# A change to a kernel

A Trainium2 kernel in raw Bass. Each change is traced through the code before it is run; then its result is given, and at the end why.

## The inputs

From the reference program:

~~~python
kernel_name = 'mk_seq_postln_d1_jaxref_r8_6acab3'
~~~

The reference program's inputs, by name, type and shape:

~~~text
L0_attn_x: float32 [4, 1024, 128]
L0_attn_W1: float32 [128, 128]
L0_attn_b1: float32 [128]
L0_attn_W2: float32 [128, 128]
L0_attn_b2: float32 [128]
L0_attn_W3: float32 [128, 128]
L0_attn_b3: float32 [128]
L0_attn_W4: float32 [128, 128]
L0_attn_b4: float32 [128]
L0_ffn_gate_w: float32 [64, 128]
L0_ffn_gate_bias: float32 [64]
L0_ffn_We_gate: float32 [64, 128, 64]
L0_ffn_We_up: float32 [64, 128, 64]
L0_ffn_We_down: float32 [64, 64, 128]
L0_ffn_Ws_gate: float32 [128, 64]
L0_ffn_Ws_up: float32 [128, 64]
L0_ffn_Ws_down: float32 [64, 128]
~~~

## The kernel

This version passes the check below. Parts that the changes do not touch are left out, as marked.

~~~python
from contextlib import ExitStack
import concourse.bass as bass
from concourse import mybir
F32 = mybir.dt.float32
F32R = mybir.dt.float32r
ALU = mybir.AluOpType
ACT = mybir.ActivationFunctionType
AX = mybir.AxisListType
P = 128
HALF = 512
EPS = 1e-5
ROUTE_SCALE = 2.5
TOP_GROUPS = 4
FAR = 1e30
GONE = -3e38
UNROLL = 4
def block_kernel(nc, x, w_qkvo, b_qkvo, gate_wT, gate_bias, w_pairs, ident_in, w_scratch, out):
    B, S, D = x.shape
    E = gate_wT.shape[1]
    F = P // 2
    GROUPS = 8
    PER_GROUP = E // GROUPS
    NT = S // P
    NH = S // HALF
    TPH = HALF // P
    PAIRS = E // 2
    QP = PAIRS + 1
    STEPS = QP * NH
    SCALE = float(D) ** -0.5
    assert D == P and NH == 2 and E == 64 and w_pairs.shape[0] == QP and PAIRS % UNROLL == 0
    ctx = ExitStack()
    with ctx:
        def sb(name, shape, dt=F32):
            return ctx.enter_context(nc.sbuf_tensor(name, shape, dt))
        ident = sb("ident", [P, P])
        identr = sb("identr", [P, P], F32R)
        w_att = sb("w_att", [P, 4, P])
        wq, wk, wv, wo = (w_att[:, i, :] for i in range(4))
        wq_s = sb("wq_s", [P, P])
        bq_s = sb("bq_s", [P, 1])
# ... lines 41 to 80 left out
        top8 = sb("top8", [P, NT, 8])
        replaced, chosen, w_raw8 = (sb(n, [P, NT, E]) for n in ("replaced", "chosen", "w_raw8"))
        w_sum, w_den, w_inv, w_scale = (sb(n, [P, NT]) for n in ("w_sum", "w_den", "w_inv", "w_scale"))
        w_tok = sb("w_tok", [P, NT, E])
        wT = sb("wT", [E, S])
        w_raw = sb("w_raw", [P, UNROLL, 3 * P])
        shared_hi = sb("shared_hi", [P, 3 * P], F32R)
        shared_lo = sb("shared_lo", [P, 3 * P], F32R)
        gu_hi = sb("gu_hi", [P, UNROLL, 2 * P], F32R)
        gu_lo = sb("gu_lo", [P, UNROLL, 2 * P], F32R)
        dn_hi = sb("dn_hi", [P, 2, P], F32R)
        dn_lo = sb("dn_lo", [P, 2, P], F32R)
        w_spread = sb("w_spread", [P, UNROLL, S])
        act_g = sb("act_g", [P, 2, HALF])
        gated = sb("gated", [P, 2, HALF])
        hid = sb("hid", [P, 2, HALF])
        hid_hi = sb("hid_hi", [P, 2, HALF], F32R)
        hid_lo = sb("hid_lo", [P, 2, HALF], F32R)
        yT = sb("yT", [P, NH, HALF])
        bn2 = sb("bn2", [P, NT, 6])
# ... lines 101 to 104 left out
        ps = ctx.enter_context(nc.psum_tensor("ps", [P, 8, HALF], F32))
        SCORES = (0, 2)
        TURN = (4, 5)
        PV, PROJ = 6, 7
        VALUES = (TURN, (PV, PROJ))
        GATE, UP, SUM = (0, 1), (2, 3), (6, 7)
        PER, FIRST, sem = {}, {}, {}
        def signal(name, per, first=0):
            PER[name], FIRST[name] = per, first
            sem[name] = ctx.enter_context(nc.semaphore(name))
# ... lines 115 to 131 left out
        for k in range(UNROLL):
            signal(f"w_in{k}", 16 * (PAIRS // UNROLL))
            signal(f"spread_in{k}", 32 * (PAIRS // UNROLL))
        signal("out_done", 16 * NH)
        def upto(name, b, k):
            return sem[name], b * PER[name] + k + FIRST[name]
        def sum_bank(b, c):
            return (TURN if isinstance(b, int) and b == B - 1 else SUM)[c]
        def very_first(b, q, pairs=1):
            return is_first(b) and isinstance(q, int) and q < pairs
        def cols(bank, t):
            return ps[:, bank, t * P:(t + 1) * P]
        def tile(m, t):
            return m[:, t * P:(t + 1) * P]
        def half(m, h):
            return m[:, h * HALF:(h + 1) * HALF]
        def split3(to, lhs, rhs, start=True, stop=True):
            nc.tensor.matmul(to, lhs[0], rhs[0], start=start, stop=False)
            nc.tensor.matmul(to, lhs[0], rhs[1], start=False, stop=False)
            return nc.tensor.matmul(to, lhs[1], rhs[0], start=False, stop=stop)
        def hold(engine):
            engine.sem_inc(sem["held"], 1)
        PARTS, LINKS = 22, 27 + 4 * NT
        signal("routing", LINKS)
        block = ctx.enter_context(nc.Block())
        N_CONST = 3
        @block.sync
        def _(sp):
            def load_x(a):
                for h in range(NH):
                    sp.dma_start(x_tok[:, TPH * h:TPH * (h + 1), :], x[a, h * HALF:(h + 1) * HALF, :].rearrange("(t p) d -> p t d", p=P)).then_inc(sem[f"x_in{h}"], 16)
            load_x(0)
            sp.dma_start(bo_row[:, :], b_qkvo[3:4, :].to_broadcast([P, D])).then_inc(sem["const_in"], 16)
            sp.dma_start(gwT[:, :], gate_wT).then_inc(sem["const_in"], 16)
            sp.dma_start(gbias[:, :], gate_bias.to_broadcast([P, E])).then_inc(sem["const_in"], 16)
            sp.dma_start(w_raw[:, 0, :], w_pairs[0, :, :]).then_inc(sem["shared_in"], 16)
            def load_pair(q, slot):
                sp.dma_start(w_raw[:, slot, :], w_pairs[q, :, :]).then_inc(sem[f"w_in{slot}"], 16)
            def load_spread(b, q, slot):
                for k in range(2):
                    row = w_scratch[b, 2 * q - 2 + k, :].rearrange("(o s) -> o s", o=1)
                    sp.dma_start(w_spread[k * F:(k + 1) * F, slot, :], row.to_broadcast([F, S])).then_inc(sem[f"spread_in{slot}"], 16)
            def slot_of(b, q):
                sp.wait_ge(*upto("dn_hi_sb", b, q - UNROLL))
                sp.wait_ge(*upto("gu_lo_sb", b, q - UNROLL))
                sp.wait_ge(*upto("dn_lo_sb", b, q - UNROLL))
                hold(sp)
            def store(b):
                for h in range(NH):
                    sp.wait_ge(*upto("y_sb", b, TPH * (h + 1)))
                    hold(sp)
                    sp.dma_start(out[b, h * HALF:(h + 1) * HALF, :].rearrange("(t p) d -> p t d", p=P),
                                 y_out[:, TPH * h:TPH * (h + 1), :]).then_inc(sem["out_done"], 16)
                sp.wait_ge(*upto("out_done", b, 16 * NH))
                hold(sp)
            def experts(b):
                for q in range(1, UNROLL + 1):
                    if not is_first(b):
                        slot_of(b, q)
                    elif q == UNROLL:
                        sp.wait_ge(sem["shared_hi_sb"], 1)
                        sp.wait_ge(sem["shared_lo_sb"], 1)
                    load_pair(q, q % UNROLL)
                sp.wait_ge(*upto("wT_out", b, 16))
                hold(sp)
                for q in range(1, UNROLL + 1):
                    if not is_first(b):
                        sp.wait_ge(*upto("m2_sb", b, NH * (q - UNROLL)))
                        hold(sp)
                    load_spread(b, q, q % UNROLL)
                def body(i):
                    for k in range(UNROLL):
                        q = UNROLL * i + 1 + k
                        slot_of(b, q)
                        load_pair(q, (k + 1) % UNROLL)
                        sp.wait_ge(*upto("m2_sb", b, NH * (q - UNROLL + 1)))
                        hold(sp)
                        load_spread(b, q, (k + 1) % UNROLL)
                body(1)
                if not is_first(b):
                    store(b - 1)
                with sp.Fori(2, PAIRS // UNROLL) as i:
                    body(i)
            def next_x(a):
                sp.wait_ge(*upto("xT_ps", a - 1, 2))
                hold(sp)
                sp.wait_ge(*upto("xb_sb", a - 1, 1))
                hold(sp)
                load_x(a)
# ... lines 221 to 228 left out
        def _(pe):
            pe.wait_ge(sem["ident_in"], 16)
            def project(a, m):
                pe.wait_ge(*upto("oT_sb", a, m + 1))
                if m:
                    pe.wait_ge(*upto("res_sb", a, 2 * m))
                elif is_third_or_later(a):
                    pe.wait_ge(*upto("y_sb", a - 2, NT))
                for t in range(2):
                    mm = nc.tensor.matmul(cols(PROJ, t), oT[:, m % 2, t * P:(t + 1) * P], wo, start=True, stop=True)
                mm.then_inc(sem["proj_ps"], 1)
            def mix(a, m, part):
                if part == 0:
                    if m == 0 and is_third_or_later(a):
                        pe.wait_ge(*upto("y_sb", a - 2, TPH))
                    if m:
                        pe.wait_ge(*upto("oT_sb", a, m))
                    pe.wait_ge(*upto("pT_lo_sb", a, 4 * (m + 1)))
                for t in range(part * TPH, (part + 1) * TPH):
                    mm = split3(ps[:, PV, 0:2 * P], (v_hi[:, t, :], v_lo[:, t, :]),
                                (pT_hi[:, m % 2, t, :], pT_lo[:, m % 2, t, :]), start=(t == 0), stop=(t == NT - 1))
                if part == 1:
                    mm.then_inc(sem["pv_ps"], 1)
            def down(b, q, slot, c, stop=False):
                if is_first(q):
                    weights = (shared_hi[:, 2 * P:3 * P], shared_lo[:, 2 * P:3 * P])
                else:
                    weights = (dn_hi[:, slot, :], dn_lo[:, slot, :])
                    if c == 0:
                        pe.wait_ge(*upto("dn_hi_sb", b, q))
                        pe.wait_ge(*upto("dn_lo_sb", b, q))
                pe.wait_ge(*upto("hid_lo_sb", b, NH * q + c + 1))
                split3(ps[:, sum_bank(b, c), :], weights, (hid_hi[:, c, :], hid_lo[:, c, :]), start=False, stop=stop).then_inc(sem["dn_ps"], 1)
            def last_down(b, c):
                down(b, PAIRS, PAIRS % 2, c, stop=True)
            def turn_y(b, c):
                pe.wait_ge(*upto("yT_sb", b, c + 1))
                for t in range(TPH):
                    mm = nc.tensor.transpose(cols(sum_bank(b, c), t), yT[:, c, t * P:(t + 1) * P], ident[:, :])
                mm.then_inc(sem["yt_ps"], 1)
            def turn_weights(a):
                pe.wait_ge(*upto("w_ready", a, 1))
                hold(pe)
                for h in range(NH):
                    for t in range(TPH):
                        mm = nc.tensor.transpose(ps[0:E, TURN[h], t * P:(t + 1) * P], w_tok[:, TPH * h + t, :], ident[:, :])
                    mm.then_inc(sem["wT_ps"], 1)
            def turn_x1(a, h):
                pe.wait_ge(*upto("x1_sb", a, TPH * (h + 1)))
                for t in range(TPH):
                    mm = nc.tensor.transpose(cols(TURN[h], t), x1[:, TPH * h + t, :], ident[:, :])
                mm.then_inc(sem["x1T_ps"], 1)
            def logits(a):
                pe.wait_ge(*upto("x1T_sb", a, NH))
                pe.wait_ge(*upto("x1T_lo_sb", a, NH))
                for j in range(NT):
                    mm = nc.tensor.matmul(ps[:, TURN[0], j * E:(j + 1) * E], tile(x1T, j), gwT[:, :], start=True, stop=True)
                mm.then_inc(sem["logit_ps"], 1)
            def attention(a):
                if is_second(a):
                    pe.wait_ge(*upto("pT_lo_sb", 0, 2 * NT))
                elif not is_first(a):
                    pe.wait_ge(*upto("wT_sb", a - 1, 2))
                for h in range(NH):
                    pe.wait_ge(*upto(f"x_in{h}", a, 16))
                    for t in range(TPH):
                        mm = nc.tensor.transpose(cols(TURN[h], t), x_tok[:, TPH * h + t, :], ident[:, :])
                    mm.then_inc(sem["xT_ps"], 1)
                if is_first(a):
                    pe.wait_ge(sem["const_dve"], 5)
                if is_second(a):
                    project(0, NT // 2 - 2)
                    mix(0, NT // 2 - 1, 0)
                    mix(0, NT // 2 - 1, 1)
                for h in range(NH):
                    if is_third_or_later(a):
# ... lines 305 to 308 left out
                    if is_second(a) and h == 0:
                        project(0, NT // 2 - 1)
                        turn_x1(0, 0)
                    if is_third_or_later(a) and h == 1:
                        turn_y(a - 2, 0)
                def values(h):
                    if is_second(a) and h == 0:
                        pe.wait_ge(*upto("res_sb", 0, NT))
                    for t in range(TPH):
                        mm = nc.tensor.matmul(cols(VALUES[is_second(a)][h], t), tile(xT, TPH * h + t), wv, start=True, stop=True)
                    mm.then_inc(sem["v_ps"], 1)
                def scores(j):
                    if j == 0:
                        for n in ("q_hi", "q_lo", "k_hi", "k_lo"):
                            pe.wait_ge(*upto(n, a, 2))
                    if j >= 2:
                        pe.wait_ge(*upto("probs_sb", a, j - 1))
                    for h in range(NH):
                        mm = split3(ps[:, SCORES[j % 2] + h, :], (tile(qT_hi, j), tile(qT_lo, j)), (half(kT_hi, h), half(kT_lo, h)))
                    mm.then_inc(sem["score_ps"], 1)
                def turn_probs(j):
                    pe.wait_ge(*upto("probs_sb", a, j + 1))
                    for h in range(NH):
                        if j == 0:
                            pe.wait_ge(*upto("v_lo_sb", a, h + 1))
                        else:
                            pe.wait_ge(*upto("pT_lo_sb", a, 2 * j - 1 + h))
                        for t in range(TPH):
                            mm = nc.tensor.transpose(cols(TURN[h], t), probs[:, j % 2, (TPH * h + t) * P:(TPH * h + t + 1) * P], ident[:, :])
                        mm.then_inc(sem["pT_ps"], 1)
# ... lines 339 to 357 left out
                        mix(a, j // 2 - 1, j % 2)
                    if j >= 4 and j % 2 == 0:
                        project(a, j // 2 - 2)
            def experts(b, ahead):
                xs = [(x1T_hi[:, b % 2, c * HALF:(c + 1) * HALF], x1T_lo[:, b % 2, c * HALF:(c + 1) * HALF]) for c in range(NH)]
                def gate_up(q, slot, c):
                    if is_first(q):
                        hi, lo = shared_hi, shared_lo
                        if is_first(b):
                            pe.wait_ge(sem["shared_hi_sb"], 1)
                            pe.wait_ge(sem["shared_lo_sb"], 1)
                    else:
                        hi, lo = gu_hi[:, slot, :], gu_lo[:, slot, :]
                        if c == 0:
                            pe.wait_ge(*upto("gu_hi_sb", b, q))
                            pe.wait_ge(*upto("gu_lo_sb", b, q))
                    if not very_first(b, q):
                        pe.wait_ge(*upto("silu_sb", b, NH * q + c - 1))
                        pe.wait_ge(*upto("m1_sb", b, NH * q + c - 1))
                    split3(ps[:, GATE[c], :], (hi[:, 0:P], lo[:, 0:P]), xs[c])
                    split3(ps[:, UP[c], :], (hi[:, P:2 * P], lo[:, P:2 * P]), xs[c]).then_inc(sem["gu_ps"], 1)
                def seed():
                    if ahead:
                        pe.wait_ge(*upto("res_sb", b + 1, NT))
                    else:
                        turn_y(b - 1, 1)
                        pe.wait_ge(*upto("wT_sb", b, 2))
                    for c in range(NH):
                        nc.tensor.matmul(ps[:, sum_bank(b, c), :], identr[:, :], xs[c][0], start=True, stop=False)
                        nc.tensor.matmul(ps[:, sum_bank(b, c), :], identr[:, :], xs[c][1], start=False, stop=False)
                def pair(q, k, between=None):
                    for c in range(NH):
                        gate_up(q, (k + 1) % UNROLL, c)
                    if between:
                        between()
                    for c in range(NH):
                        down(b, q - 1, k % 2, c)
# ... lines 395 to 430 left out
            with pe.Fori(1, B - 1) as b:
                attention(b + 1)
                experts(b, ahead=True)
            experts(B - 1, ahead=False)
            for c in range(NH):
                last_down(B - 1, c)
            for c in range(NH):
                turn_y(B - 1, c)
        @block.scalar
        def _(act):
            act.dma_start(ident[:, :], ident_in).then_inc(sem["ident_in"], 16)
            act.dma_start(w_att[:, :, :], w_qkvo.rearrange("n a b -> a n b")).then_inc(sem["w_att_in"], 16)
            with nc.allow_non_contiguous_dma(reason="four short bias columns"):
                act.dma_start(bias_cols[:, :], b_qkvo.rearrange("n d -> d n")).then_inc(sem["w_att_in"], 16)
            act.wait_ge(sem["w_att_in"], 32)
            act.wait_ge(sem["const_dve"], 5)
            def copy(to, of):
                return nc.scalar.activation(to, of, ACT.Copy)
            def out_turned(a, m):
                act.wait_ge(*upto("pv_ps", a, m + 1))
                if m >= 2:
                    act.wait_ge(*upto("proj_ps", a, m - 1))
                copy(oT[:, m % 2, :], ps[:, PV, 0:2 * P]).then_inc(sem["oT_sb"], 1)
            def attention(a, prepare=None):
                act.wait_ge(*upto("xT_ps", a, 1))
                copy(half(xT, 0), ps[:, TURN[0], :]).then_inc(sem["xT_a"], 1)
                if is_second(a):
                    out_turned(0, NT // 2 - 1)
                for h in range(NH):
                    if is_third_or_later(a):
                        summed(a - 2, h)
                    act.wait_ge(*upto("q_ps", a, h + 1))
                    nc.scalar.activation(half(qT_hi, h), ps[:, SCORES[0] + h, :], ACT.Identity, bias=bq_s[:, 0:1]).then_inc(sem["q_hi"], 1)
                    act.wait_ge(*upto("k_ps", a, h + 1))
                    nc.scalar.activation(half(kT_hi, h), ps[:, SCORES[1] + h, :], ACT.Identity, bias=bias_cols[:, 1:2]).then_inc(sem["k_hi"], 1)
                    if is_second(a) and h == 0:
                        turned_x1(0, 0)
                def values_hi(h):
                    act.wait_ge(*upto("v_ps", a, h + 1))
                    copy(v_hi[:, TPH * h:TPH * (h + 1), :].rearrange("p t d -> p (t d)"), ps[:, VALUES[is_second(a)][h], :]).then_inc(sem["v_hi_sb"], 1)
                def exps(j):
                    act.wait_ge(*upto("max_sb", a, j + 1))
                    if j >= 2:
                        act.wait_ge(*upto("pT_ps", a, 2 * (j - 1)))
                    nc.scalar.activation(probs[:, j % 2, :], ps[:, SCORES[j % 2]:SCORES[j % 2] + 2, :].rearrange("p a b -> p (a b)"),
                                         ACT.Exp, bias=neg_max[:, j:j + 1], accum_out=row_sum[:, j:j + 1]).then_inc(sem["probs_sb"], 1)
                def probs_hi(j):
                    m = j // 2
                    if m >= 2 and j % 2 == 0:
                        act.wait_ge(*upto("pv_ps", a, m - 1))
                    for h in range(NH):
                        act.wait_ge(*upto("pT_ps", a, 2 * j + h + 1))
                        copy(pT_hi[:, m % 2, TPH * h:TPH * (h + 1), (j % 2) * P:(j % 2 + 1) * P],
                             ps[:, TURN[h], :].rearrange("p (t d) -> p t d", d=P)).then_inc(sem["pT_hi_sb"], 1)
# ... lines 485 to 491 left out
                for j in range(NT):
# ... lines 493 to 495 left out
                        out_turned(a, j // 2 - 2)
                    probs_hi(j)
                    if j == 2 and prepare:
                        prepare()
                    if j == 2 and is_first(a):
                        act.wait_ge(sem["shared_in"], 16)
                        copy(shared_hi[:, :], w_raw[:, 0, :]).then_inc(sem["shared_hi_sb"], 1)
                out_turned(a, NT // 2 - 2)
            def turned_x1(a, h):
                act.wait_ge(*upto("x1T_ps", a, h + 1))
                copy(half(x1T, h), ps[:, TURN[h], :]).then_inc(sem["x1T_sb"], 1)
                copy(x1T_hi[:, a % 2, h * HALF:(h + 1) * HALF], ps[:, TURN[h], :]).then_inc(sem["x1T_hi_sb"], 1)
            def exp_logits(a):
                act.wait_ge(*upto("logit_ps", a, 1))
                nc.scalar.activation(exp_neg[:, :, :].rearrange("p t e -> p (t e)"), ps[:, TURN[0], :], ACT.Exp, scale=-1.0).then_inc(sem["exp_sb"], 1)
            def turned_weights(a):
                for h in range(NH):
                    act.wait_ge(*upto("wT_ps", a, h + 1))
                    copy(half(wT, h), ps[0:E, TURN[h], :]).then_inc(sem["wT_sb"], 1)
            def gu_split(b, q, slot, loads):
                act.wait_ge(sem[f"w_in{slot}"], b * PER[f"w_in{slot}"] + 16 * loads)
                if not very_first(b, q, pairs=3):
                    act.wait_ge(*upto("gu_ps", b, NH * (q - 2)))
                copy(gu_hi[:, slot, :], w_raw[:, slot, 0:2 * P]).then_inc(sem["gu_hi_sb"], 1)
            def dn_split(b, q, raw, slot):
                if not very_first(b, q, pairs=3):
                    act.wait_ge(*upto("dn_ps", b, NH * (q - 1)))
                copy(dn_hi[:, slot, :], w_raw[:, raw, 2 * P:3 * P]).then_inc(sem["dn_hi_sb"], 1)
            def prepare(b):
                gu_split(b, 1, 1, 1)
                gu_split(b, 2, 2, 1)
            def summed(b, c):
                act.wait_ge(*upto("dn_ps", b, STEPS - 1 + c))
                copy(yT[:, c, :], ps[:, sum_bank(b, c), :]).then_inc(sem["yT_sb"], 1)
            def experts(b, ahead):
                def silu(q, c):
                    act.wait_ge(*upto("gu_ps", b, NH * q + c + 1))
                    if not very_first(b, q):
                        act.wait_ge(*upto("m1_sb", b, NH * q + c - 1))
                    nc.scalar.activation(act_g[:, c, :], ps[:, GATE[c], :], ACT.Silu).then_inc(sem["silu_sb"], 1)
                def hid_split(q):
                    act.wait_ge(*upto("m2_sb", b, NH * q + 1))
                    if not very_first(b, q):
                        act.wait_ge(*upto("dn_ps", b, NH * q - 1))
                    copy(hid_hi[:, 0, :], hid[:, 0, :]).then_inc(sem["hid_hi_a"], 1)
                def body(i, last=False, beside=False):
                    for k in range(UNROLL):
                        q = UNROLL * i + 1 + k
                        silu(q, 0)
                        if not (last and k >= UNROLL - 2):
                            gu_split(b, q + 2, (k + 3) % UNROLL, i + (1 if k + 2 < UNROLL else 2))
                        dn_split(b, q, (k + 1) % UNROLL, (k + 1) % 2)
                        silu(q, 1)
                        hid_split(q)
                        if ahead and last and k == 0:
                            turned_weights(b + 1)
                        if beside and k == 1:
                            turned_x1(b + 1, 0)
                            turned_x1(b + 1, 1)
                        if beside and k == 2:
                            exp_logits(b + 1)
                silu(0, 0)
                if ahead:
                    if is_first(b):
                        turned_weights(0)
                    out_turned(b + 1, NT // 2 - 1)
                else:
                    summed(b - 1, 0)
                silu(0, 1)
                if not ahead:
                    summed(b - 1, 1)
                hid_split(0)
                bodies = PAIRS // UNROLL
                if ahead:
                    body(0, beside=True)
                with act.Fori(1 if ahead else 0, bodies - 1) as i:
                    body(i)
                body(bodies - 1, last=True)
# ... lines 574 to 584 left out
        def _(gp):
            gp.wait_ge(sem["brow_sb"], 1)
            def power(to, of):
                return nc.gpsimd.tensor_tensor(to, of, minus_half[:, :], ALU.pow)
            def subtract(to, a, hi):
                return nc.gpsimd.tensor_tensor(to, a, hi.bitcast(F32), ALU.subtract)
            def x_and_bias(a):
                for h in range(NH):
                    gp.wait_ge(*upto(f"x_in{h}", a, 16))
                nc.gpsimd.tensor_tensor(x_b[:, :, :], x_tok[:, :, :], b_row[:, :].unsqueeze(1).to_broadcast([P, NT, D]), ALU.add).then_inc(sem["xb_sb"], 1)
            def root(a, h):
                gp.wait_ge(*upto("ve_sb", a, h + 1))
                power(rstd[:, TPH * h:TPH * (h + 1)], var_eps[:, TPH * h:TPH * (h + 1)]).then_inc(sem["rstd_sb"], 1)
            def store_weights(a):
                gp.wait_ge(*upto("wT_sb", a, 2))
                hold(gp)
                gp.dma_start(w_scratch[a, :, :], wT[:, :]).then_inc(sem["wT_out"], 16)
            def root_y(b, h):
                gp.wait_ge(*upto("ve2_sb", b, h + 1))
                power(rstd2[:, TPH * h:TPH * (h + 1)], var_eps2[:, TPH * h:TPH * (h + 1)]).then_inc(sem["rstd2_sb"], 1)
            def gu_split(b, q, slot):
                gp.wait_ge(*upto("gu_hi_sb", b, q))
                subtract(gu_lo[:, slot, :], w_raw[:, slot, 0:2 * P], gu_hi[:, slot, :]).then_inc(sem["gu_lo_sb"], 1)
            def dn_split(b, q, raw, slot):
                gp.wait_ge(*upto("dn_hi_sb", b, q))
                subtract(dn_lo[:, slot, :], w_raw[:, raw, 2 * P:3 * P], dn_hi[:, slot, :]).then_inc(sem["dn_lo_sb"], 1)
            def prepare(b):
                for q in (1, 2):
                    gu_split(b, q, q)
            def experts(b, ahead):
                def hid_split(q, c):
                    gp.wait_ge(*upto(("hid_hi_a", "hid_hi_d")[c], b, q + 1))
                    subtract(hid_lo[:, c, :], hid[:, c, :], hid_hi[:, c, :]).then_inc(sem["hid_lo_sb"], 1)
                hid_split(0, 0)
                hid_split(0, 1)
                if ahead:
                    root(b + 1, 1)
                def body(i, last=False, finish=False):
                    for k in range(UNROLL):
                        q = UNROLL * i + 1 + k
                        if not (last and k >= UNROLL - 2):
                            gu_split(b, q + 2, (k + 3) % UNROLL)
                        dn_split(b, q, (k + 1) % UNROLL, (k + 1) % 2)
                        if finish and k == 0:
                            for h in range(NH):
                                root_y(b - 1, h)
                        hid_split(q, 0)
                        hid_split(q, 1)
                if not ahead:
                    body(0, finish=True)
                with gp.Fori(0 if ahead else 1, PAIRS // UNROLL - 1) as i:
                    body(i)
                body(PAIRS // UNROLL - 1, last=True)
                if ahead:
                    store_weights(b + 1)
            x_and_bias(0)
            gp.wait_ge(sem["shared_hi_sb"], 1)
            subtract(shared_lo[:, :], w_raw[:, 0, :], shared_hi[:, :]).then_inc(sem["shared_lo_sb"], 1)
            root(0, 0)
            root(0, 1)
            x_and_bias(1)
            prepare(0)
            root(1, 0)
            store_weights(0)
# ... lines 649 to 656 left out
            prepare(B - 1)
            experts(B - 1, ahead=False)
            for h in range(NH):
                root_y(B - 1, h)
        @block.vector
        def _(ve):
            v = nc.vector
            v.memset(minus_half[:, :], -0.5).then_inc(sem["y_sb"], 1)
            v.memset(picked[:, :, :], GONE).then_inc(sem["const_dve"], 1)
            ve.wait_ge(sem["ident_in"], 16)
            v.tensor_copy(identr[:, :], ident[:, :]).then_inc(sem["const_dve"], 1)
            ve.wait_ge(sem["w_att_in"], 32)
            v.tensor_scalar(wq_s[:, :], wq, SCALE, None, ALU.mult).then_inc(sem["const_dve"], 1)
            v.tensor_scalar(bq_s[:, :], bias_cols[:, 0:1], SCALE, None, ALU.mult).then_inc(sem["const_dve"], 1)
            v.tensor_copy(bv_spread[:, :], bias_cols[:, 2:3].to_broadcast([P, P])).then_inc(sem["const_dve"], 1)
            def rest(to, of, bias, hi):
                return v.scalar_tensor_tensor(out=to, in0=of, scalar=bias, in1=hi.bitcast(F32), op0=ALU.add, op1=ALU.subtract)
            def residual(a, m):
                two = slice(2 * m, 2 * m + 2)
                ve.wait_ge(*upto("probs_sb", a, 2 * m + 2))
                v.reciprocal(inv_sum[:, two], row_sum[:, two]).then_inc(sem["inv_sb"], 1)
                ve.wait_ge(*upto("inv_sb", a, m + 1))
                ve.wait_ge(*upto("proj_ps", a, m + 1))
                ve.wait_ge(*upto("xb_sb", a, 1))
                for j in (2 * m, 2 * m + 1):
                    v.scalar_tensor_tensor(out=x_res[:, j, :], in0=cols(PROJ, j % 2), scalar=inv_sum[:, j:j + 1],
                                           in1=x_b[:, j, :], op0=ALU.mult, op1=ALU.add).then_inc(sem["res_sb"], 1)
            def moments(a, h):
                quad = slice(TPH * h, TPH * (h + 1))
                for j in range(TPH * h, TPH * (h + 1)):
                    ve.wait_ge(*upto("res_sb", a, j + 1))
                    v.bn_stats(bn[:, j, :], x_res[:, j, :]).then_inc(sem["bn_sb"], 1)
                for j in range(TPH * h, TPH * (h + 1)):
                    ve.wait_ge(*upto("bn_sb", a, j + 1))
                    hold(ve)
                    v.bn_aggr(mv[:, j, :], bn[:, j, :]).then_inc(sem["mv_sb"], 1)
                ve.wait_ge(*upto("mv_sb", a, TPH * (h + 1)))
                v.tensor_scalar(var_eps[:, quad], mv[:, quad, 1], EPS, None, ALU.add).then_inc(sem["ve_sb"], 1)
            def normalise(a, h):
                ve.wait_ge(*upto("rstd_sb", a, h + 1))
                for j in range(TPH * h, TPH * (h + 1)):
                    v.tensor_scalar(x1[:, j, :], x_res[:, j, :], mv[:, j, 0:1], rstd[:, j:j + 1],
                                    ALU.subtract, ALU.mult).then_inc(sem["x1_sb"], 1)
            def moments_y(b, h):
                quad = slice(TPH * h, TPH * (h + 1))
                ve.wait_ge(*upto("yt_ps", b, h + 1))
                for t in range(TPH):
                    v.bn_stats(bn2[:, TPH * h + t, :], cols(sum_bank(b, h), t)).then_inc(sem["bn2_sb"], 1)
                for t in range(TPH):
                    j = TPH * h + t
                    ve.wait_ge(*upto("bn2_sb", b, j + 1))
                    hold(ve)
                    v.bn_aggr(mv2[:, j, :], bn2[:, j, :]).then_inc(sem["mv2_sb"], 1)
                ve.wait_ge(*upto("mv2_sb", b, TPH * (h + 1)))
                v.tensor_scalar(var_eps2[:, quad], mv2[:, quad, 1], EPS, None, ALU.add).then_inc(sem["ve2_sb"], 1)
            def normalise_y(b, h):
                ve.wait_ge(*upto("rstd2_sb", b, h + 1))
                for t in range(TPH):
                    j = TPH * h + t
                    v.tensor_scalar(y_out[:, j, :], cols(sum_bank(b, h), t), mv2[:, j, 0:1], rstd2[:, j:j + 1],
                                    ALU.subtract, ALU.mult).then_inc(sem["y_sb"], 1)
            def attention(a):
                ve.wait_ge(*upto("xT_ps", a, 2))
# ... lines 720 to 735 left out
                def values_lo(h):
                    ve.wait_ge(*upto("v_hi_sb", a, h + 1))
                    v.tensor_tensor(v_lo[:, TPH * h:TPH * (h + 1), :].rearrange("p t d -> p (t d)"), ps[:, VALUES[is_second(a)][h], :],
                                    v_hi[:, TPH * h:TPH * (h + 1), :].rearrange("p t d -> p (t d)").bitcast(F32),
                                    ALU.subtract).then_inc(sem["v_lo_sb"], 1)
                def row_max(j):
                    ve.wait_ge(*upto("score_ps", a, j + 1))
                    v.tensor_reduce(neg_max[:, j:j + 1], ps[:, SCORES[j % 2]:SCORES[j % 2] + 2, :].rearrange("p a b -> p (a b)"),
                                    AX.X, ALU.max, negate=True).then_inc(sem["max_sb"], 1)
                def probs_lo(j):
                    m = j // 2
                    at = slice((j % 2) * P, (j % 2 + 1) * P)
                    for h in range(NH):
                        ve.wait_ge(*upto("pT_hi_sb", a, 2 * j + h + 1))
                        v.tensor_tensor(pT_lo[:, m % 2, TPH * h:TPH * (h + 1), at], ps[:, TURN[h], :].rearrange("p (t d) -> p t d", d=P),
                                        pT_hi[:, m % 2, TPH * h:TPH * (h + 1), at].bitcast(F32), ALU.subtract).then_inc(sem["pT_lo_sb"], 1)
                values_lo(0)
                row_max(0)
# ... lines 754 to 758 left out
                if is_first(a):
                    ve.wait_ge(sem["const_in"], 16 * N_CONST)
                    ve.wait_ge(sem["brow_ps"], 1)
                    v.tensor_tensor(b_row[:, :], cols(PROJ, 0), bo_row[:, :], ALU.add).then_inc(sem["brow_sb"], 1)
# ... lines 763 to 778 left out
            def turned_x1_lo(a, h):
                ve.wait_ge(*upto("x1T_hi_sb", a, h + 1))
                v.tensor_tensor(x1T_lo[:, a % 2, h * HALF:(h + 1) * HALF], ps[:, TURN[h], :],
                                x1T_hi[:, a % 2, h * HALF:(h + 1) * HALF].bitcast(F32), ALU.subtract).then_inc(sem["x1T_lo_sb"], 1)
            class Chain:
                def __init__(self, start):
                    self.start, self.links = start, 0
                def before(self):
                    ve.wait_ge(sem["routing"], self.start + self.links)
                def link(self, instruction):
                    instruction.then_inc(sem["routing"], 1)
                    self.links += 1
            def choose(a, part, chain):
                def flat(m):
                    return m[:, :, :, :].rearrange("p t g e -> p (t g) e")
# ... lines 794 to 849 left out
                elif part == 20:
# ... lines 851 to 853 left out
                    chain.before()
                    step(v.tensor_scalar(w_scale[:, :], w_inv[:, :], ROUTE_SCALE, None, ALU.mult))
                elif part == 21:
                    v.tensor_tensor(w_tok[:, :, :], w_raw8[:, :, :], w_scale[:, :].unsqueeze(2).to_broadcast([P, NT, E]),
                                    ALU.mult).then_inc(sem["w_ready"], 1)
            def experts(b, ahead):
                def hidden(q, c, spread=None, loads=None):
                    n = NH * q + c
                    ve.wait_ge(*upto("silu_sb", b, n + 1))
                    if not very_first(b, q):
                        ve.wait_ge(*upto("m2_sb", b, n - 1))
                    v.tensor_tensor(gated[:, c, :], act_g[:, c, :], ps[:, UP[c], :], ALU.mult).then_inc(sem["m1_sb"], 1)
                    ve.wait_ge(*upto("m1_sb", b, n + 1))
                    if not very_first(b, q):
                        ve.wait_ge(*upto("hid_lo_sb", b, n - 1))
                    if not is_first(q):
                        ve.wait_ge(sem[f"spread_in{spread}"], b * PER[f"spread_in{spread}"] + 32 * loads)
                        m2 = v.tensor_tensor(hid[:, c, :], gated[:, c, :], half(w_spread[:, spread, :], c), ALU.mult)
                    else:
                        m2 = v.tensor_copy(hid[:, c, :], gated[:, c, :])
                    m2.then_inc(sem["m2_sb"], 1)
                    if c == 1:
                        ve.wait_ge(*upto("m2_sb", b, n + 1))
                        if not very_first(b, q):
                            ve.wait_ge(*upto("dn_ps", b, n - 1))
                        v.tensor_copy(hid_hi[:, 1, :], hid[:, 1, :]).then_inc(sem["hid_hi_d"], 1)
                def pair(i, k):
                    for c in range(NH):
                        hidden(UNROLL * i + 1 + k, c, (k + 1) % UNROLL, i + 1)
                bodies = PAIRS // UNROLL
                if ahead:
                    residual(b + 1, NT // 2 - 2)
                hidden(0, 0)
                if ahead:
                    normalise(b + 1, 0)
                    residual(b + 1, NT // 2 - 1)
                else:
                    moments_y(b - 1, 0)
                hidden(0, 1)
# ... lines 893 to 928 left out
            for h in range(NH):
                normalise_y(B - 1, h)
def is_first(n):
    return isinstance(n, int) and n == 0
def is_second(n):
    return isinstance(n, int) and n == 1
def is_third_or_later(n):
    return not (isinstance(n, int) and n < 2)
def kernel(**inputs):
    import numpy as np
    import concourse.bacc as bacc
    from concourse.bass_utils import run_bass_kernel_spmd
    a = {k: np.asarray(v) for k, v in inputs.items()}
    x = np.ascontiguousarray(a["L0_attn_x"])
    B, S, D = x.shape
    E, _, F = a["L0_ffn_We_gate"].shape
    def pairs(routed, shared, axis):
        all_ = np.concatenate([shared[None], np.zeros_like(shared)[None], routed])
        return np.concatenate([all_[0::2], all_[1::2]], axis=axis)
    w_pairs = np.concatenate([
        pairs(a["L0_ffn_We_gate"], a["L0_ffn_Ws_gate"], 2),
        pairs(a["L0_ffn_We_up"], a["L0_ffn_Ws_up"], 2),
        pairs(a["L0_ffn_We_down"], a["L0_ffn_Ws_down"], 1),
    ], axis=2)
    arrays = {
        "x": x,
        "w_qkvo": np.stack([a[f"L0_attn_W{i}"] for i in (1, 2, 3, 4)]),
        "b_qkvo": np.stack([a[f"L0_attn_b{i}"] for i in (1, 2, 3, 4)]),
        "gate_wT": np.ascontiguousarray(a["L0_ffn_gate_w"].T),
        "gate_bias": a["L0_ffn_gate_bias"][None],
        "w_pairs": np.ascontiguousarray(w_pairs),
        "ident_in": np.eye(P, dtype=np.float32),
    }
    nc = bacc.Bacc("TRN2", target_bir_lowering=False, num_devices=1)
    args = [nc.dram_tensor(n, v.shape, mybir.dt.from_np(v.dtype), kind="ExternalInput").ap() for n, v in arrays.items()]
    args.append(nc.dram_tensor("w_scratch", (B, E, S), F32, kind="Internal").ap())
    args.append(nc.dram_tensor("out", x.shape, F32, kind="ExternalOutput").ap())
    block_kernel(nc, *args)
    r = run_bass_kernel_spmd(nc, [arrays], core_ids=[0])
    return r.results[0]["out"]
~~~

## The check

Each version is built for the chip and then run in the instruction-level simulator with its race detector on. The run must end, and the outputs must be finite and agree with the reference within bounds. A version can fail by a data race, a semaphore race, a deadlock, NaN or inf, wrong values, a read of memory that it has not written, or a refusal by the build. The simulator fills memory that was never written with NaN and refuses most reads of bytes that still belong to an earlier tile.

## Change 1, to the kernel above

~~~diff
--- before.py
+++ after.py
@@ -14,7 +14,7 @@
 FAR = 1e30
 GONE = -3e38
 UNROLL = 4
-def block_kernel(nc, x, w_qkvo, b_qkvo, gate_wT, gate_bias, w_pairs, ident_in, w_scratch, out):
+def block_kernel(nc, x, w_qkvo, b_qkvo, gate_wT, gate_bias, w_pairs, w_shared, ident_in, w_scratch, out):
     B, S, D = x.shape
     E = gate_wT.shape[1]
     F = P // 2
@@ -27,7 +27,7 @@
     QP = PAIRS + 1
     STEPS = QP * NH
     SCALE = float(D) ** -0.5
-    assert D == P and NH == 2 and E == 64 and w_pairs.shape[0] == QP and PAIRS % UNROLL == 0
+    assert D == P and NH == 2 and E == 64 and w_pairs.shape[0] == PAIRS and PAIRS % UNROLL == 0
     ctx = ExitStack()
     with ctx:
         def sb(name, shape, dt=F32):
@@ -84,8 +84,8 @@
         w_tok = sb("w_tok", [P, NT, E])
         wT = sb("wT", [E, S])
         w_raw = sb("w_raw", [P, UNROLL, 3 * P])
-        shared_hi = sb("shared_hi", [P, 3 * P], F32R)
-        shared_lo = sb("shared_lo", [P, 3 * P], F32R)
+        shared_hi = sb("shared_hi", [P, 2 * P], F32R)
+        shared_lo = sb("shared_lo", [P, 2 * P], F32R)
         gu_hi = sb("gu_hi", [P, UNROLL, 2 * P], F32R)
         gu_lo = sb("gu_lo", [P, UNROLL, 2 * P], F32R)
         dn_hi = sb("dn_hi", [P, 2, P], F32R)
@@ -139,6 +139,8 @@
             return (TURN if isinstance(b, int) and b == B - 1 else SUM)[c]
         def very_first(b, q, pairs=1):
             return is_first(b) and isinstance(q, int) and q < pairs
+        def units(q):
+            return slice(F, P) if is_first(q) else slice(0, P)
         def cols(bank, t):
             return ps[:, bank, t * P:(t + 1) * P]
         def tile(m, t):
@@ -154,7 +156,7 @@
         PARTS, LINKS = 22, 27 + 4 * NT
         signal("routing", LINKS)
         block = ctx.enter_context(nc.Block())
-        N_CONST = 3
+        N_CONST = 4
         @block.sync
         def _(sp):
             def load_x(a):
@@ -164,9 +166,9 @@
             sp.dma_start(bo_row[:, :], b_qkvo[3:4, :].to_broadcast([P, D])).then_inc(sem["const_in"], 16)
             sp.dma_start(gwT[:, :], gate_wT).then_inc(sem["const_in"], 16)
             sp.dma_start(gbias[:, :], gate_bias.to_broadcast([P, E])).then_inc(sem["const_in"], 16)
-            sp.dma_start(w_raw[:, 0, :], w_pairs[0, :, :]).then_inc(sem["shared_in"], 16)
+            sp.dma_start(w_raw[:, 0, 0:2 * P], w_shared).then_inc(sem["shared_in"], 16)
             def load_pair(q, slot):
-                sp.dma_start(w_raw[:, slot, :], w_pairs[q, :, :]).then_inc(sem[f"w_in{slot}"], 16)
+                sp.dma_start(w_raw[:, slot, :], w_pairs[q - 1, :, :]).then_inc(sem[f"w_in{slot}"], 16)
             def load_spread(b, q, slot):
                 for k in range(2):
                     row = w_scratch[b, 2 * q - 2 + k, :].rearrange("(o s) -> o s", o=1)
@@ -251,14 +253,14 @@
                     mm.then_inc(sem["pv_ps"], 1)
             def down(b, q, slot, c, stop=False):
                 if is_first(q):
-                    weights = (shared_hi[:, 2 * P:3 * P], shared_lo[:, 2 * P:3 * P])
+                    weights = (shared_hi[units(q), P:2 * P], shared_lo[units(q), P:2 * P])
                 else:
                     weights = (dn_hi[:, slot, :], dn_lo[:, slot, :])
                     if c == 0:
                         pe.wait_ge(*upto("dn_hi_sb", b, q))
                         pe.wait_ge(*upto("dn_lo_sb", b, q))
                 pe.wait_ge(*upto("hid_lo_sb", b, NH * q + c + 1))
-                split3(ps[:, sum_bank(b, c), :], weights, (hid_hi[:, c, :], hid_lo[:, c, :]), start=False, stop=stop).then_inc(sem["dn_ps"], 1)
+                split3(ps[:, sum_bank(b, c), :], weights, (hid_hi[units(q), c, :], hid_lo[units(q), c, :]), start=False, stop=stop).then_inc(sem["dn_ps"], 1)
             def last_down(b, c):
                 down(b, PAIRS, PAIRS % 2, c, stop=True)
             def turn_y(b, c):
@@ -295,7 +297,7 @@
                         mm = nc.tensor.transpose(cols(TURN[h], t), x_tok[:, TPH * h + t, :], ident[:, :])
                     mm.then_inc(sem["xT_ps"], 1)
                 if is_first(a):
-                    pe.wait_ge(sem["const_dve"], 5)
+                    pe.wait_ge(sem["const_dve"], 7)
                 if is_second(a):
                     project(0, NT // 2 - 2)
                     mix(0, NT // 2 - 1, 0)
@@ -312,6 +314,8 @@
                     if is_third_or_later(a) and h == 1:
                         turn_y(a - 2, 0)
                 def values(h):
+                    if is_first(a) and h == 0:
+                        pe.wait_ge(sem["const_in"], 16 * N_CONST)
                     if is_second(a) and h == 0:
                         pe.wait_ge(*upto("res_sb", 0, NT))
                     for t in range(TPH):
@@ -361,21 +365,20 @@
             def experts(b, ahead):
                 xs = [(x1T_hi[:, b % 2, c * HALF:(c + 1) * HALF], x1T_lo[:, b % 2, c * HALF:(c + 1) * HALF]) for c in range(NH)]
                 def gate_up(q, slot, c):
-                    if is_first(q):
-                        hi, lo = shared_hi, shared_lo
-                        if is_first(b):
-                            pe.wait_ge(sem["shared_hi_sb"], 1)
-                            pe.wait_ge(sem["shared_lo_sb"], 1)
-                    else:
-                        hi, lo = gu_hi[:, slot, :], gu_lo[:, slot, :]
-                        if c == 0:
-                            pe.wait_ge(*upto("gu_hi_sb", b, q))
-                            pe.wait_ge(*upto("gu_lo_sb", b, q))
+                    if is_first(b) and is_first(q):
+                        pe.wait_ge(sem["shared_hi_sb"], 1)
+                        pe.wait_ge(sem["shared_lo_sb"], 1)
+                    if not is_first(q) and c == 0:
+                        pe.wait_ge(*upto("gu_hi_sb", b, q))
+                        pe.wait_ge(*upto("gu_lo_sb", b, q))
                     if not very_first(b, q):
                         pe.wait_ge(*upto("silu_sb", b, NH * q + c - 1))
                         pe.wait_ge(*upto("m1_sb", b, NH * q + c - 1))
-                    split3(ps[:, GATE[c], :], (hi[:, 0:P], lo[:, 0:P]), xs[c])
-                    split3(ps[:, UP[c], :], (hi[:, P:2 * P], lo[:, P:2 * P]), xs[c]).then_inc(sem["gu_ps"], 1)
+                    if is_first(q):
+                        split3(ps[:, GATE[c], :], (shared_hi[:, 0:P], shared_lo[:, 0:P]), xs[c]).then_inc(sem["gu_ps"], 1)
+                    else:
+                        split3(ps[:, GATE[c], :], (gu_hi[:, slot, 0:P], gu_lo[:, slot, 0:P]), xs[c])
+                        split3(ps[:, UP[c], :], (gu_hi[:, slot, P:2 * P], gu_lo[:, slot, P:2 * P]), xs[c]).then_inc(sem["gu_ps"], 1)
                 def seed():
                     if ahead:
                         pe.wait_ge(*upto("res_sb", b + 1, NT))
@@ -439,11 +442,12 @@
         @block.scalar
         def _(act):
             act.dma_start(ident[:, :], ident_in).then_inc(sem["ident_in"], 16)
-            act.dma_start(w_att[:, :, :], w_qkvo.rearrange("n a b -> a n b")).then_inc(sem["w_att_in"], 16)
+            act.dma_start(w_att[:, 0:2, :], w_qkvo[0:2, :, :].rearrange("n a b -> a n b")).then_inc(sem["w_att_in"], 16)
             with nc.allow_non_contiguous_dma(reason="four short bias columns"):
                 act.dma_start(bias_cols[:, :], b_qkvo.rearrange("n d -> d n")).then_inc(sem["w_att_in"], 16)
+            act.dma_start(w_att[:, 2:4, :], w_qkvo[2:4, :, :].rearrange("n a b -> a n b")).then_inc(sem["const_in"], 16)
             act.wait_ge(sem["w_att_in"], 32)
-            act.wait_ge(sem["const_dve"], 5)
+            act.wait_ge(sem["const_dve"], 7)
             def copy(to, of):
                 return nc.scalar.activation(to, of, ACT.Copy)
             def out_turned(a, m):
@@ -499,7 +503,7 @@
                         prepare()
                     if j == 2 and is_first(a):
                         act.wait_ge(sem["shared_in"], 16)
-                        copy(shared_hi[:, :], w_raw[:, 0, :]).then_inc(sem["shared_hi_sb"], 1)
+                        copy(shared_hi[:, :], w_raw[:, 0, 0:2 * P]).then_inc(sem["shared_hi_sb"], 1)
                 out_turned(a, NT // 2 - 2)
             def turned_x1(a, h):
                 act.wait_ge(*upto("x1T_ps", a, h + 1))
@@ -532,12 +536,13 @@
                     act.wait_ge(*upto("gu_ps", b, NH * q + c + 1))
                     if not very_first(b, q):
                         act.wait_ge(*upto("m1_sb", b, NH * q + c - 1))
-                    nc.scalar.activation(act_g[:, c, :], ps[:, GATE[c], :], ACT.Silu).then_inc(sem["silu_sb"], 1)
+                    gate = slice(0, F) if is_first(q) else slice(0, P)
+                    nc.scalar.activation(act_g[units(q), c, :], ps[gate, GATE[c], :], ACT.Silu).then_inc(sem["silu_sb"], 1)
                 def hid_split(q):
                     act.wait_ge(*upto("m2_sb", b, NH * q + 1))
                     if not very_first(b, q):
                         act.wait_ge(*upto("dn_ps", b, NH * q - 1))
-                    copy(hid_hi[:, 0, :], hid[:, 0, :]).then_inc(sem["hid_hi_a"], 1)
+                    copy(hid_hi[units(q), 0, :], hid[units(q), 0, :]).then_inc(sem["hid_hi_a"], 1)
                 def body(i, last=False, beside=False):
                     for k in range(UNROLL):
                         q = UNROLL * i + 1 + k
@@ -639,7 +644,7 @@
                     store_weights(b + 1)
             x_and_bias(0)
             gp.wait_ge(sem["shared_hi_sb"], 1)
-            subtract(shared_lo[:, :], w_raw[:, 0, :], shared_hi[:, :]).then_inc(sem["shared_lo_sb"], 1)
+            subtract(shared_lo[:, :], w_raw[:, 0, 0:2 * P], shared_hi[:, :]).then_inc(sem["shared_lo_sb"], 1)
             root(0, 0)
             root(0, 1)
             x_and_bias(1)
@@ -663,6 +668,9 @@
             v = nc.vector
             v.memset(minus_half[:, :], -0.5).then_inc(sem["y_sb"], 1)
             v.memset(picked[:, :, :], GONE).then_inc(sem["const_dve"], 1)
+            v.memset(hid[:, :, :], 0.0).then_inc(sem["const_dve"], 1)
+            ve.wait_ge(sem["const_dve"], 2)
+            v.tensor_copy(hid_hi[:, :, :], hid[:, :, :]).then_inc(sem["const_dve"], 1)
             ve.wait_ge(sem["ident_in"], 16)
             v.tensor_copy(identr[:, :], ident[:, :]).then_inc(sem["const_dve"], 1)
             ve.wait_ge(sem["w_att_in"], 32)
@@ -862,7 +870,8 @@
                     ve.wait_ge(*upto("silu_sb", b, n + 1))
                     if not very_first(b, q):
                         ve.wait_ge(*upto("m2_sb", b, n - 1))
-                    v.tensor_tensor(gated[:, c, :], act_g[:, c, :], ps[:, UP[c], :], ALU.mult).then_inc(sem["m1_sb"], 1)
+                    up = GATE[c] if is_first(q) else UP[c]
+                    v.tensor_tensor(gated[units(q), c, :], act_g[units(q), c, :], ps[units(q), up, :], ALU.mult).then_inc(sem["m1_sb"], 1)
                     ve.wait_ge(*upto("m1_sb", b, n + 1))
                     if not very_first(b, q):
                         ve.wait_ge(*upto("hid_lo_sb", b, n - 1))
@@ -870,13 +879,13 @@
                         ve.wait_ge(sem[f"spread_in{spread}"], b * PER[f"spread_in{spread}"] + 32 * loads)
                         m2 = v.tensor_tensor(hid[:, c, :], gated[:, c, :], half(w_spread[:, spread, :], c), ALU.mult)
                     else:
-                        m2 = v.tensor_copy(hid[:, c, :], gated[:, c, :])
+                        m2 = v.tensor_copy(hid[units(q), c, :], gated[units(q), c, :])
                     m2.then_inc(sem["m2_sb"], 1)
                     if c == 1:
                         ve.wait_ge(*upto("m2_sb", b, n + 1))
                         if not very_first(b, q):
                             ve.wait_ge(*upto("dn_ps", b, n - 1))
-                        v.tensor_copy(hid_hi[:, 1, :], hid[:, 1, :]).then_inc(sem["hid_hi_d"], 1)
+                        v.tensor_copy(hid_hi[units(q), 1, :], hid[units(q), 1, :]).then_inc(sem["hid_hi_d"], 1)
                 def pair(i, k):
                     for c in range(NH):
                         hidden(UNROLL * i + 1 + k, c, (k + 1) % UNROLL, i + 1)
@@ -942,14 +951,13 @@
     x = np.ascontiguousarray(a["L0_attn_x"])
     B, S, D = x.shape
     E, _, F = a["L0_ffn_We_gate"].shape
-    def pairs(routed, shared, axis):
-        all_ = np.concatenate([shared[None], np.zeros_like(shared)[None], routed])
-        return np.concatenate([all_[0::2], all_[1::2]], axis=axis)
-    w_pairs = np.concatenate([
-        pairs(a["L0_ffn_We_gate"], a["L0_ffn_Ws_gate"], 2),
-        pairs(a["L0_ffn_We_up"], a["L0_ffn_Ws_up"], 2),
-        pairs(a["L0_ffn_We_down"], a["L0_ffn_Ws_down"], 1),
-    ], axis=2)
+    def side_by_side(w, axis):
+        return np.concatenate([w[0::2], w[1::2]], axis=axis)
+    w_pairs = np.concatenate([side_by_side(a[f"L0_ffn_We_{n}"], axis) for n, axis in (("gate", 2), ("up", 2), ("down", 1))], axis=2)
+    w_shared = np.zeros((P, 2 * P), np.float32)
+    w_shared[:, 0:F] = a["L0_ffn_Ws_gate"]
+    w_shared[:, F:P] = a["L0_ffn_Ws_up"]
+    w_shared[F:P, P:2 * P] = a["L0_ffn_Ws_down"]
     arrays = {
         "x": x,
         "w_qkvo": np.stack([a[f"L0_attn_W{i}"] for i in (1, 2, 3, 4)]),
@@ -957,6 +965,7 @@
         "gate_wT": np.ascontiguousarray(a["L0_ffn_gate_w"].T),
         "gate_bias": a["L0_ffn_gate_bias"][None],
         "w_pairs": np.ascontiguousarray(w_pairs),
+        "w_shared": w_shared,
         "ident_in": np.eye(P, dtype=np.float32),
     }
     nc = bacc.Bacc("TRN2", target_bir_lowering=False, num_devices=1)
~~~

### Trace

1. The hunks, in order.
- Signature and assert: adds `w_shared`; `w_pairs.shape[0]` becomes PAIRS = 32.
- `shared_hi`/`shared_lo` shrink to 2P columns.
- `units(q)`: partitions 64:128 for q = 0, else 0:128.
- `N_CONST` 3 → 4.
- SP: the shared load fills `w_raw[:, 0, 0:256]`; `load_pair` reads `w_pairs[q - 1]`.
- PE `down`: q = 0 contracts over partitions 64:128 of `shared_*` and `hid_hi`/`hid_lo`.
- PE `const_dve` wait 5 → 7; new `const_in` wait in `values`.
- PE `gate_up`: q = 0 makes one product into GATE only.
- ACT: `w_att` load split in two, the second half on `const_in`; `const_dve` 5 → 7; `shared_hi`, `silu` and `hid_split` sliced.
- GpSimd: `shared_lo` sliced.
- DVE: memset of `hid`, copy to `hid_hi`; `hidden` sliced, with up read from GATE at q = 0.
- Host: `w_pairs` without the shared pair, new `w_shared`.

2. Host packing. The old `all_` was shared, zeros, r0, r1, ..., so pair q held r(2q-2) and r(2q-1). The new `side_by_side` entry q-1 holds w[2q-2], w[2q-1]: the same. Gate is joined on axis 2 and down on axis 1; both give [32, 128, 128], then width 384. `load_pair` trips: q = 1 reads entry 0; `body(1)` reads q = 5..8, entries 4..7; the last trip i = 7 gives q = 29..32, entries 28..31. In bounds. The `arrays` order matches the signature: `w_pairs`, `w_shared`, `ident_in`.

3. Does the q = 0 arithmetic match? `w_shared[:, 0:64]` is gate and `[:, 64:128]` is up, so one product into GATE[c] puts gate on partitions 0:64 and up on 64:128. `silu` reads `ps[0:64, GATE[c]]` and writes `act_g[64:128]`. `hidden` multiplies `act_g[64:128]` by `ps[64:128, GATE[c]]`. `hid[64:128]` meets down weights at `w_shared[64:128, 128:256]`. The values are the shared expert's.

4. Operand legality. The two matmul operands of `down` both start at partition 64 with 64 rows; the Trainium skill's TensorE page lets row tiles start at 0/32/64/96 and ties the row position to the operands' start partition. Output covers 128 partitions of one bank. The DVE product has one SBUF and one PSUM input, both at 64. The ACT read at 0 and write at 64 are whole-quadrant starts of 64 lanes; the skill does not forbid input and output starting apart, and it describes VectorE instructions whose output quadrant is tracked separately from the inputs. This does not prove the ACT case, so a small doubt remains.

5. Do row tiles collide in the SUM bank? The seed uses 128 rows, then `down(0)` rows 64:128, then `down(1)` 128 rows. The PSUM page warns of different row tiles writing one bank at the same time. Here consecutive products share rows 64:128, and the TensorE page states that matmuls start and complete in program order. There is no second disjoint row tile, such as 0:64, beside it. The seed's `start=True` set the bits on all columns and quadrants, so `start=False` adds.

6. GATE now has a second reader, DVE. Is its overwrite guarded? `gate_up(1, c)` waits `silu_sb` and `m1_sb` at 2 + c - 1 = c + 1, so both the silu and the m1 of (0, c) are done. For b ≥ 1, `gate_up(0, c)` waits b·66 + c - 1: the previous block's q = 32, half c has index 64 + c, completing count 65 + c = 66 + c - 1. ACT's and DVE's reads of the bank are ordered by `silu_sb`. UP[c] is untouched at q = 0, and its next write at q = 1 waits m1 of (0, c), later than m1 of (32, c). `gu_ps` still rises once per (q, c), so the counts stand.

7. GpSimd's `subtract(hid_lo[:, c, :], hid[:, c, :], hid_hi[:, c, :])` still covers all partitions at q = 0. Who writes rows 0:64 first? In block 0, `v.memset(hid, 0.0)` and then the copy into `hid_hi`. The copy waits `const_dve` ≥ 2: `picked` and `hid` are the only increments issued before it, so the copy sees the memset. GpSimd waits `hid_hi_a`; ACT raised it after `const_dve` ≥ 7, which includes both writes. Half 1 follows on GpSimd after that wait. Rows 0:64 of `hid_lo` become zero and are not read by `down(0)`. In later blocks these rows hold pair 32's finite data.

8. Are those old rows safe against the next writer? `hid` at q = 1, half c: DVE waits `hid_lo_sb` 2 + c - 1 = c + 1, so the full-height read is over. `hid_hi` half 0 at q = 1: ACT waits `dn_ps` ≥ 1, and `down(0, 0)` itself waited `hid_lo_sb` ≥ 1. Half 1: DVE waits `dn_ps` n - 1 = 2. `down(0, 1)` waited `hid_lo_sb` ≥ 2. In block 0 the write of `hid_hi[64:128, 0]` by ACT follows the `const_dve` wait; DVE's own later writes follow `silu_sb`, which follows the same wait. Closed on both halves.

9. `const_dve` total: picked, hid, hid_hi, identr, wq_s, bq_s, bv_spread = 7. The two printed waits for all constants ask 7. ACT waits after issuing its loads, and DVE needs only `ident_in` and `w_att_in`, so no cycle.

10. The split `w_att`. `w_att_in` gets 16 (wq, wk) + 16 (biases) = 32; DVE's `wq_s`, `bq_s` and `bv_spread` need only wq and the bias columns. wk on PE follows `const_dve` ≥ 7, hence `w_att_in` ≥ 32. wv and wo arrive on `const_in`, now 3 SP loads + 1 ACT load = 64. Both printed waits ask 64, the whole total, so the mixture of queues cannot meet it early. PE waits before the first wv product. wo's first use, the bias row for `brow_ps`, sits in left-out lines of attention; if it follows `values(0)` it is covered. `project` comes later on PE. DVE's wait for `b_row` is also 64.

11. Slot 0 of `w_raw`: the shared load covers columns 0:256, and `shared_hi` and `shared_lo` read exactly those. `load_pair(4, 0)` waits both semaphores at 1 before overwriting. Columns 256:384 are first read by `dn_split` after a full load. In `gate_up` the waits on `shared_*_sb` for block 0 and on `gu_*_sb` for q ≥ 1 survive the rewrite. `act_g` and `gated` rows 0:64 are not read at q = 0, and q = 1 writes them before use.

12. Weighing. The riskiest new access is GpSimd's full-height read of `hid` and `hid_hi` at q = 0, closed by the memset, the copy and ACT's `const_dve` ≥ 7. The remaining doubts are the left-out reader of wo and the shifted ACT output; no printed line makes either fail. The forecast is that the version passes.

Verdict before the run: it passes the check (chance of passing: 85 in 100).

### Result

The version passed the check.

## Why change 1 passed

A near version failed with a data race:

~~~text
RaceCondition: Serialization hazard (Pool instruction with Q7 core 4 reading SBUF partitions 64-79 then Pool instruction with Q7 core 0 reading SBUF partitions 64-79): the earlier instruction is Pool instruction #13 and engine Pool is only synchronized with Pool instructions through #10 when the current instruction issues; two Q7 cores both reading, or both writing, the same 16 SBUF partitions at the same time can corrupt data and hang the Pool engine (seen on trn2 hardware). Make the Pool engine wait for the earlier instruction's completion before it issues the current one.
Earlier instruction:
[cut]
~~~

From that version to this one:

~~~diff
--- before.py
+++ after.py
@@ -298,5 +298,5 @@
                     mm.then_inc(sem["xT_ps"], 1)
                 if is_first(a):
-                    pe.wait_ge(sem["const_dve"], 5)
+                    pe.wait_ge(sem["const_dve"], 7)
                 if is_second(a):
                     project(0, NT // 2 - 2)
@@ -448,5 +448,5 @@
             act.dma_start(w_att[:, 2:4, :], w_qkvo[2:4, :, :].rearrange("n a b -> a n b")).then_inc(sem["const_in"], 16)
             act.wait_ge(sem["w_att_in"], 32)
-            act.wait_ge(sem["const_dve"], 5)
+            act.wait_ge(sem["const_dve"], 7)
             def copy(to, of):
                 return nc.scalar.activation(to, of, ACT.Copy)
@@ -620,5 +620,5 @@
                 def hid_split(q, c):
                     gp.wait_ge(*upto(("hid_hi_a", "hid_hi_d")[c], b, q + 1))
-                    subtract(hid_lo[units(q), c, :], hid[units(q), c, :], hid_hi[units(q), c, :]).then_inc(sem["hid_lo_sb"], 1)
+                    subtract(hid_lo[:, c, :], hid[:, c, :], hid_hi[:, c, :]).then_inc(sem["hid_lo_sb"], 1)
                 hid_split(0, 0)
                 hid_split(0, 1)
@@ -669,4 +669,7 @@
             v.memset(minus_half[:, :], -0.5).then_inc(sem["y_sb"], 1)
             v.memset(picked[:, :, :], GONE).then_inc(sem["const_dve"], 1)
+            v.memset(hid[:, :, :], 0.0).then_inc(sem["const_dve"], 1)
+            ve.wait_ge(sem["const_dve"], 2)
+            v.tensor_copy(hid_hi[:, :, :], hid[:, :, :]).then_inc(sem["const_dve"], 1)
             ve.wait_ge(sem["ident_in"], 16)
             v.tensor_copy(identr[:, :], ident[:, :]).then_inc(sem["const_dve"], 1)
~~~

The easiest break is GpSimd's hi/lo split at q = 0. ACT, DVE and PE work there on `units(0)`, partitions 64:128, but this version leaves Pool with `subtract(hid_lo[:, c, :], hid[:, c, :], hid_hi[:, c, :])`, which starts at partition 0. Every Pool core then keeps the 16 partitions it has in the other full-height Pool instructions.

The near version wrote `hid_lo[units(q), c, :]`. Cores are counted from the operand's start partition, so core 0 then read partitions 64-79 while core 4 of an earlier full-height instruction, #13, could still be reading them. The message states the rule: two Q7 cores must not both read, or both write, the same 16 partitions at once without a wait for completion. The Trainium skill's GPSIMD page adds that consecutive Pool instructions are no barrier between cores. The message is cut; the later instruction is likely `hid_split(0, 0)` in block 0.

Full height costs an initialisation, because rows 0:64 are read before any pair writes them. `v.memset(hid[:, :, :], 0.0)` and the copy into `hid_hi` supply it. ACT's `act.wait_ge(sem["const_dve"], 7)` precedes the `hid_hi_a` increment on which GpSimd waits. Behaviour on a chip: not run.

The trace in hindsight. The forecast was right. Step 7 decided it: it followed rows 0:64 of `hid` and `hid_hi` from the memset and copy to Pool's full-height read, through `const_dve` ≥ 7, and the recount of seven increments agrees. It closed the initialisation risk but never asked why Pool alone stays full height, so the hazard between Q7 cores went unexamined. The pass settles, for the simulator only, step 4's doubt over ACT's output at partition 64 from input at 0. Step 10 left the first use of wo to left-out lines; the run met no fault there.

To carry over. When a change narrows work to upper partitions, check each Pool instruction's start partition against its unsynchronised Pool neighbours; if Pool stays at full height instead, check who first writes the unused rows and which wait orders that write.
